# A change to a kernel

A Trainium2 kernel in raw Bass. Each change is traced through the code before it is run; then its result is given, and at the end why.

## The inputs

From the reference program:

~~~python
kernel_name = 'mk_gnn_resnorm_d4_gnn_r8_68a773'
~~~

The reference program's inputs, by name, type and shape:

~~~text
x: float32 [6250, 128]
src: int32 [106250]
dst: int32 [106250]
edge_type_8: int32 [106250]
edge_weight: float32 [106250]
L0_gnn_coef1: float32 [8, 4]
L0_gnn_bases1: float32 [4, 128, 128]
L0_gnn_loopw1: float32 [128, 128]
L0_gnn_bias1: float32 [128]
L0_gnn_coef2: float32 [8, 4]
L0_gnn_bases2: float32 [4, 128, 128]
L0_gnn_loopw2: float32 [128, 128]
L0_gnn_bias2: float32 [128]
L0_gnn_coef3: float32 [8, 4]
L0_gnn_bases3: float32 [4, 128, 128]
L0_gnn_loopw3: float32 [128, 128]
L0_gnn_bias3: float32 [128]
L1_gnn_W: float32 [128, 256]
L1_gnn_b: float32 [128]
L2_gnn_w1: float32 [8, 128, 128]
L2_gnn_sl1: float32 [128, 128]
L2_gnn_b1: float32 [128]
L2_gnn_w2: float32 [8, 128, 128]
L2_gnn_sl2: float32 [128, 128]
L2_gnn_b2: float32 [128]
L3_gnn_W: float32 [128, 256]
L3_gnn_b: float32 [128]
~~~

## The kernel

This version passes the check below. Parts that the changes do not touch are left out, as marked.

~~~python
import concourse.bass as bass
from concourse import mybir
from contextlib import ExitStack
F32 = mybir.dt.float32
BF16 = mybir.dt.bfloat16
U8 = mybir.dt.uint8
I32 = mybir.dt.int32
ALU = mybir.AluOpType
ACT = mybir.ActivationFunctionType
AX = mybir.AxisListType
DVE = mybir.EngineType.DVE
SP = mybir.EngineType.SP
D = 128
N_NODES = 6250
# ... lines 15 to 17 left out
WIN = 16
KEYS = WIN * N_RELS
HALF = 8
RING = 2 * HALF
BLOCKS = 8
BLOCK = 104
TILES = BLOCKS * BLOCK
TURNS = TILES // RING
QUAD = 4
QUADS = TURNS // QUAD
# ... lines 28 to 37 left out
MAX_PASSES = -(-N_NODES // WIN)
# ... lines 39 to 43 left out
OCTS = D // SPAN
LOWS = -(-N_NODES // OCTS)
COLS = OCTS * LOWS
PER_OCT = 2675
OCT_SHIFT = 19
assert all(n * PER_OCT >> OCT_SHIFT == n // LOWS for n in range(N_NODES))
# ... lines 50 to 62 left out
HALVES = FILLS // 4
# ... lines 64 to 67 left out
PIECE = 448
# ... lines 69 to 78 left out
NATURAL = KEYS + LOWS
# ... lines 80 to 101 left out
def edge_passes(eng, P, more, before, turn, opened=None, moved=None):
    with eng.If(more > 0):
        with eng.Fori(0, more) as p:
            if opened:
                opened(p)
            with eng.Fori(0, TURNS) as i:
                turn(i, eng.snap(P * (before * TURNS) + p * TURNS + i))
            if moved:
                moved(p)
def edge_chunks(nc, eng, P, more, before, turn, round_end, step, last, lag):
    def rounds(c):
        start = eng.value_load(round_end[0:1, bass.ds(c, 1)], min_val=0, max_val=TURNS)
        end = eng.value_load(round_end[0:1, bass.ds(c + 1, 1)], min_val=0, max_val=TURNS)
        with eng.If(start < end):
            with eng.Fori(0, end - start) as n:
                i = nc.s_assert_within(start + n, min_val=0, max_val=TURNS - 1,
                                       skip_runtime_bounds_check_because="rounds before end, which is TURNS at most")
                turn(i, eng.snap(P * (before * TURNS) + more * TURNS + i))
# ... lines 120 to 126 left out
    for c in range(CHUNKS, last):
        step(c, c % 2, c // 2, None)
def extra_slices(eng, more_slices, run, after=None):
# ... lines 130 to 134 left out
def is_chunk(c):
    return type(c) is not int or 0 <= c < CHUNKS
def range_of(c):
    return [c in chunks for chunks in RANGE_CHUNKS].index(True)
def blocks_of(c):
    return -(-LAST // D) if type(c) is int and c == CHUNKS - 1 else SUB
# ... lines 141 to 144 left out
def build(nc, x, x_cols, src, src_cols, dst, etype, weight_cols, coefs, bases, loops, rel_ws, mean_ws, biases, mean_biases, out):
    with ExitStack() as ctx:
        def sb(name, shape, dt=F32):
            return ctx.enter_context(nc.sbuf_tensor(name, shape, dt))
        def bank(name):
            return ctx.enter_context(nc.psum_tensor(name, [128, 512], F32))
# ... lines 151 to 155 left out
        adjacency, adjacency_more = ([nc.dram_tensor(name + of, (NP * COLS,), dt, kind="Internal").ap()
                                      for of, dt in (("_w", F32), ("_n", BF16))] for name in ("adjacency", "adjacency_more"))
# ... lines 158 to 161 left out
        bulk = sb("bulk", [D, 3 * RING * D + 3 * D * LANES])
        rows_in = bulk[:, 0:RING * D].rearrange("p (s d) -> p s d", d=D)
        onehot = bulk[:, RING * D:2 * RING * D].rearrange("p (s n) -> p s n", n=KEYS)
        sums = bulk[:, 2 * RING * D:3 * RING * D].rearrange("p (h r t v) -> p h r t v", h=2, r=N_RELS, v=WIN)
        scratch = bulk[:, 3 * RING * D:3 * RING * D + 3 * D * LANES]
# ... lines 167 to 175 left out
        kept_from = 8 * LOWS + 8 * D + 8 * LOWS
        def pairs(at, first, n, many):
            return [at[:, first + f * 2 * n:first + (f + 1) * 2 * n].rearrange("p (w n) -> p w n", w=2) for f in range(many)]
        low_hots = pairs(scratch, 0, LOWS, 4) + pairs(spare, 0, LOWS, 4)
        row_hots = pairs(scratch, 8 * LOWS, D, 4) + pairs(spare, 8 * LOWS, D, 1) + pairs(scratch, kept_from, D, 3)
        low_marks, row_marks = ([hots[f].rearrange("p w n -> p (w n)").bitcast(BF16)[:, h * 2 * n:(h + 1) * 2 * n]
                                 .rearrange("p (w n) -> p w n", w=2) for h in range(2) for f in range(4)]
                                for hots, n in ((low_hots, LOWS), (row_hots, D)))
        staged_w = [scratch[:, 8 * LOWS + 8 * D + s * 4 * LOWS:8 * LOWS + 8 * D + (s + 1) * 4 * LOWS] for s in range(2)]
        staged = [staged_w, [at[:, 0:2 * LOWS].bitcast(BF16) for at in staged_w]]
        dst_i, type_i, next_i = (scratch[0:BLOCK, n * BLOCKS * D:(n + 1) * BLOCKS * D].bitcast(I32)
# ... lines 187 to 189 left out
        srcT_i = sb("srcT_i", [D, TILES + RING], I32)
        low = sb("low", [BLOCK, BLOCKS])
        high = sb("high", [BLOCK, BLOCKS])
        span = sb("span", [BLOCK, 1])
        keyT = sb("keyT", [D, TILES])
        first_window = sb("first_window", [1, TILES], I32)
# ... lines 196 to 198 left out
        tile_i = sb("tile_i", [BLOCK, BLOCKS], I32)
        tile_round = sb("tile_round", [BLOCK, BLOCKS])
        chunk_end = sb("chunk_end", [BLOCK, CHUNKS])
        begun = sb("begun", [BLOCK, CHUNKS, BLOCKS])
        begun_last = sb("begun_last", [BLOCK, CHUNKS])
# ... lines 204 to 209 left out
        unsorted = sb("unsorted", [BLOCK, 1])
        above = sb("above", [D, D])
        counts = sb("counts", [D, LANES])
        through = sb("through", [D, LANES])
# ... lines 214 to 247 left out
        dst_f, type_f = (hT[0:BLOCK, n * BLOCKS * D:(n + 1) * BLOCKS * D].rearrange("p (c e) -> p c e", e=D) for n in range(2))
# ... lines 249 to 252 left out
            (spare, N_RELS * 4),
            (basis[:, :, :, :].rearrange("p n b d -> p (n b d)"), 3 * N_BASES * 2),
            (keyT[:, :], TILES * 2 // D),
            (srcT_i[:, 0:TILES], TILES * 2 // D))]
        assert sum(blocks for _, blocks in part_homes) >= 2 * DST_BLOCKS
        def x_part(k, n, end):
            at = k * DST_BLOCKS + n
            for home, blocks in part_homes:
                if at < blocks:
                    return home[:, at * D:(at + end - n) * D]
                at -= blocks
        def part_groups():
            cuts, at = {0, 4, DST_BLOCKS}, 0
            for _, blocks in part_homes:
                at += blocks
                cuts |= {at - k * DST_BLOCKS for k in range(2)}
            cuts = sorted(n for n in cuts if 0 <= n <= DST_BLOCKS)
            return list(zip(cuts, cuts[1:]))
        PART_GROUPS = part_groups()
        y = sb("y", [D, 2, CHUNK])
        rows = sb("rows", [D, 2, SUB, D])
        stats = sb("stats", [128, 2, SUB, 6])
        mv = sb("mv", [128, 2, SUB, 2])
        std = sb("std", [128, 2, SUB])
# ... lines 277 to 287 stand in the diff
        weights_in, late_weights_in = sem("weights_in"), sem("late_weights_in")
        dve_step = sem("dve_step")
        key_set, low_set = sem("key_set"), sem("low_set")
        turned_in = sem("turned_in")
        tables_set = sem("tables_set")
        row_read = sem("row_read")
        passes_set = sem("passes_set")
        gathered = [sem(f"gathered{s}") for s in range(RING)]
        lend_set = sem("lend_set")
        lent_in, lent_landed, lent_placed = sem("lent_in"), sem("lent_landed"), sem("lent_placed")
        onehot_ready = [sem(f"onehot_ready{q}") for q in range(4)]
        summed = [sem(f"summed{q}") for q in range(4)]
        evacuated = [sem(f"evacuated{q}") for q in range(4)]
        messaged = [sem(f"messaged{h}") for h in range(2)]
        added = sem("added")
        pass_moved = sem("pass_moved")
        waits_passed = sem("waits_passed")
        lanes_set = sem("lanes_set")
        pass_opened = sem("pass_opened")
        steps_in, wgt_in, edges_out, weights_turned, weights_kept, weights_out = (
            sem("steps_in"), sem("wgt_in"), sem("edges_out"), sem("weights_turned"), sem("weights_kept"), sem("weights_out"))
        steps_marked, steps_counted, counts_set, counts_summed, need_set, need_turned = (
            sem("steps_marked"), sem("steps_counted"), sem("counts_set"), sem("counts_summed"), sem("need_set"), sem("need_turned"))
        slices_set, at_set = sem("slices_set"), sem("at_set")
# ... lines 312 to 314 left out
        hots_made, filled, fill_kept = sem("hots_made"), sem("filled"), sem("fill_kept")
# ... lines 316 to 325 left out
        acc_lin, acc_set = sem("acc_lin"), sem("acc_set")
# ... lines 327 to 339 left out
        GATHER_PASS = 16 * TURNS
        def count(P, p, layers_before, i):
            return P * (layers_before * TURNS) + p * TURNS + i
        rows_from = [x] + [tables[(l - 1) % 2] for l in range(1, len(LAYERS))]
        def gathers(s):
            return GATHER_PASS - 16 * QUADS if s == RING - 1 else GATHER_PASS
        def apart(eng):
            eng.sem_inc(waits_passed, 1)
        def store(eng, l, c, j):
            eng.wait_ge(rows_ready, c + (l * CHUNKS + 5))
            if 1 < l < len(LAYERS) - 1 and type(c) is int and c == CHUNKS - 1:
# ... lines 351 to 354 left out
            elif type(c) is int and c == CHUNKS - 1:
# ... lines 356 to 363 left out
        def _(sp):
            block_of = "(c p e) -> p c e"
            sp.dma_start(dst_i, dst.rearrange(block_of, p=BLOCK, e=D)).then_inc(dst_in, 16)
            sp.dma_start(srcT_i[:, :], src_cols).then_inc(src_in, 16)
            sp.dma_start(lend_at[:, :].rearrange("o (n e) -> o n e", e=D),
                         src[0:TILES * D].rearrange("(n o e) -> o n e", o=QUAD * RING, e=D)[QUAD * RING - 1:QUAD * RING, :, :]).then_inc(lent_in, 16)
            sp.dma_start(type_i, etype.rearrange(block_of, p=BLOCK, e=D)).then_inc(type_in, 16)
# ... lines 371 to 374 left out
            def fetch(l, n, K):
# ... lines 376 to 378 left out
                for first in range(0, D, LOADED):
                    _, offsets = nc.values_load_multi_w_load_instructions(
                        lend_at[0:1, n * D + first:n * D + first + LOADED], engines=[SP], min_val=0, max_val=(N_NODES - 1) * ROW_BYTES,
                        skip_runtime_bounds_check_because="sources are numbers of nodes")
# ... lines 383 to 385 left out
            def place(n, K):
# ... lines 387 to 390 left out
                sp.dma_start(rows_in[:, RING - 1, :], lent[:, n % 2, :]).then_inc(lent_placed, 16)
            def reaching(flat, first, end):
                return bass.AP(tensor=flat.tensor, offset=flat.offset + first * STEP, ap=[[STEP, end - first], [1, D]])
            def table_part(n):
                def part_of(rows_of, parts, k):
                    return rows_of * k // parts, rows_of * (k + 1) // parts
                first, end = part_of(STEPS + 1, QUADS, n)
                sp.dma_start(edge_rows[first:end, 0:D].bitcast(I32), reaching(src, first, end)).then_inc(edges_out, 16)
                first, end = part_of(WHOLE, QUADS, n)
                sp.dma_start(edge_rows[first:end, D:2 * D].bitcast(I32), reaching(dst, first, end)).then_inc(edges_out, 16)
                if n >= WEIGHTS_FROM:
                    sp.wait_ge(weights_out, 32)
                    first, end = part_of(WHOLE, QUADS - WEIGHTS_FROM, n - WEIGHTS_FROM)
# ... lines 404 to 443 left out
            for l, layer in enumerate(LAYERS):
# ... lines 445 to 450 left out
                for h in range(2):
                    sp.wait_ge(messaged[h], sp.snap(P * (REL_BEFORE[l] * TURNS) + 1))
# ... lines 453 to 464 left out
        def _(pool):
# ... lines 466 to 468 left out
            nc.gpsimd.iota(iota[:, 0:KEYS].rearrange("p (r v) -> p r v", v=WIN), [[1, N_RELS], [N_RELS, WIN]],
                           base=0, channel_multiplier=0, allow_small_or_imprecise_dtypes=True).then_inc(consts_set, 1)
            nc.gpsimd.iota(iota[:, KEYS:NATURAL], [[1, LOWS]], base=0, channel_multiplier=0,
# ... lines 472 to 477 left out
            nc.gpsimd.iota(tile_i[:, :], [[BLOCK, BLOCKS]], base=0, channel_multiplier=1).then_inc(consts_set, 1)
# ... lines 479 to 486 left out
            pool.sem_inc(lists_lowered, 1)
# ... lines 488 to 496 left out
            def gather_again(n, built, passed):
# ... lines 498 to 512 left out
                pool.sem_inc(lists_lowered, 1)
            for l, layer in enumerate(LAYERS):
# ... lines 515 to 526 left out
                with pool.Fori(0, P) as p:
                    pool.sem_inc(pass_opened, 1)
# ... lines 529 to 532 left out
                    for i in range(TURNS):
                        for h in range(2):
                            pool.wait_ge(summed[2 * h + 1], k + (i + 1))
                            apart(pool)
                            for s in range(HALF * h, HALF * (h + 1)):
                                if s == RING - 1 and i % QUAD == QUAD - 1:
                                    continue
                                nc.gpsimd.indirect_dma_start(
                                    out=rows_in[:, s, :], out_offset=None, in_=rows_of[:, :],
                                    in_offset=bass.IndirectOffsetOnAxis(ap=srcT_i[:, i * RING + s:i * RING + s + 1], axis=0),
                                ).then_inc(gathered[s], 16)
                    with pool.If(p < more):
                        pool.wait_ge(summed[3], count(P, p, r, TURNS) + 1)
                        apart(pool)
                        for h in range(2):
                            pool.inc_swdge_sem(gathered[HALF * h:HALF * (h + 1)], [gathers(s) for s in range(HALF * h, HALF * (h + 1))],
                                               mode="sub")
                if l == 0:
                    pool.wait_ge(at_set, 1)
                    pool.wait_ge(edges_out, 16 * (3 * QUADS - WEIGHTS_FROM) + 32)
                    gather_lists()
        @block.scalar
        def _(act):
            act.sem_inc(evacuated[2], 1)
            act.sem_inc(evacuated[3], 1)
# ... lines 558 to 564 stand in the diff
            act.wait_ge(consts_set, 3)
            act.activation(std[:, 0, 0:1], eps[:, 0:1], ACT.Sqrt)
            act.dma_start(loop_w[:, :, :], loops).then_inc(weights_in, 16)
            act.dma_start(bias[:, :], biases).then_inc(weights_in, 16)
            act.dma_start(coef_row[:, :], coefs).then_inc(weights_in, 16)
            act.dma_start(basis[:, :, :, :], bases).then_inc(weights_in, 16)
            act.dma_start(weightT, weight_cols).then_inc(wgt_in, 16)
            act.dma_start(step_i[:, :].unsqueeze(2), dst.rearrange("(p c s) -> p c s", c=STEP_COLS, s=STEP)[:, :, 0:1],
                          allow_slow_non_contiguous=True).then_inc(steps_in, 16)
            most, row_of = (BLOCKS - 1) * BLOCK * D, D * (BLOCK - 1)
            act.dma_start(next_i[:, 0:BLOCKS - 1, :], dst[1:1 + most].rearrange("(c p e) -> p c e", p=BLOCK, e=D)).then_inc(steps_in, 16)
            act.dma_start(next_i[0:BLOCK - 1, BLOCKS - 1, :], dst[1 + most:1 + most + row_of].rearrange("(p e) -> p e", e=D))\
               .then_inc(steps_in, 16)
            act.dma_start(next_i[BLOCK - 1:BLOCK, BLOCKS - 1, 0:D - 1], dst[1 + most + row_of:TILES * D].rearrange("(o e) -> o e", o=1))\
               .then_inc(steps_in, 16)
            act.dma_start(next_i[BLOCK - 1:BLOCK, BLOCKS - 1, D - 1:D], dst[TILES * D - 1:TILES * D].rearrange("(o e) -> o e", o=1))\
               .then_inc(steps_in, 16)
            for b in range(2):
                act.wait_ge(turned_in, b + 2)
                act.activation(keyT[:, b * 4 * BLOCK:(b + 1) * 4 * BLOCK], SUM[b][:, 0:4 * BLOCK], ACT.Copy).then_inc(tables_set, 1)
            act.wait_ge(turned_in, 4)
            act.activation(coef[:, :, :, :].rearrange("p n r b -> p (n r b)"), AGG[:, 0:3 * N_RELS * N_BASES],
                           ACT.Copy).then_inc(tables_set, 1)
# ... lines 588 to 590 left out
            def keep_x(stage, c, bank):
                act.wait_ge(back_turned, c + (stage * CHUNKS + 5))
                act.activation(xT[:, held(c)], bank[:, 0:blocks_of(c) * D], ACT.Copy).then_inc(x_kept, 1)
            def start_acc(layer, c, j):
                act.wait_ge(acc_lin, c + (REL_BEFORE[LAYERS.index(layer)] * CHUNKS + 1))
                at = cols(c) if layer is LAYERS[0] else held(c)
                act.activation(acc[:, at], LIN[j % 2][:, 0:at.size], ACT.Identity,
                               bias=bias[:, layer["lin"]:layer["lin"] + 1]).then_inc(acc_set, 1)
            def keep_weights():
                act.wait_ge(lanes_set, 3)
                act.dma_start(edge_rows[WHOLE:STEPS + 1, D:2 * D].bitcast(I32), far_i[:, :]).then_inc(edges_out, 16)
                act.dma_start(edge_rows[WHOLE:STEPS + 1, 2 * D:3 * D], ones[0:REACH, :]).then_inc(edges_out, 16)
                for n, (first, end) in enumerate(WEIGHT_ROUNDS):
                    act.wait_ge(weights_turned, n + 1)
                    act.activation(weight_rows[:, first:end, :].rearrange("p b e -> p (b e)"), AGG[:, 0:(end - first) * D],
                                   ACT.Copy).then_inc(weights_kept, 1)
                act.wait_ge(weights_kept, 2)
                full = TILES // D
                act.dma_start(weight_flat[0:full * D * D].rearrange("(b t e) -> t b e", t=D, e=D), weight_rows[:, 0:full, :])\
                   .then_inc(weights_out, 16)
                act.dma_start(weight_flat[full * D * D:TILES * D].rearrange("(t e) -> t e", e=D),
                              weight_rows[0:TILES - full * D, full, :]).then_inc(weights_out, 16)
            def keep_lists(n):
                for turn_of, (t, first, end) in enumerate(ROUND_GROUPS):
                    act.wait_ge(list_turned, n * LIST_ROUNDS + (turn_of + 1))
                    apart(act)
                    act.activation((low_key, row_key, weight_of)[t][:, first * D:end * D],
                                   DENSE[turn_of % 4][:, 0:(end - first) * D], ACT.Copy).then_inc(list_kept, 1)
            def keep_fill(m, matrix, H, at, f):
                s = f // 2
                if f % 2 == 0:
                    act.wait_ge(a_out[s], H * 16 + 16)
# ... lines 623 to 631 stand in the diff
            def build_again(m, B):
                with act.Fori(0, HALVES) as at:
                    H = act.snap(B * HALVES + at)
                    for f in range(4):
                        keep_fill(m, adjacency_more[m], H, at, f)
            act.wait_ge(passes_set, 1)
            act.wait_ge(round_ends_set, 1)
            P = act.value_load(passes[0:1, 0:1], min_val=1, max_val=MAX_PASSES)
            more = act.value_load(passes[0:1, 1:2], min_val=0, max_val=MAX_PASSES - 1)
            more_slices = None
            for l, layer in enumerate(LAYERS):
                rel = layer["kind"] == REL
                r = REL_BEFORE[l]
                if rel:
                    chunk_loop(act, lambda c, j, n: start_acc(layer, c, j))
                    if l == 1:
                        keep_lists(0)
                    def evacuate_half(h, k, between=None):
                        act.wait_ge(messaged[h], k + 1)
                        for q in (2 * h, 2 * h + 1):
                            act.wait_ge(summed[q], k + 1 + q % 2)
                            act.activation(
                                sums[:, h, :, 4 * (q % 2):4 * (q % 2) + 4, :].rearrange("p r t v -> p t r v"),
                                SUM[q % 2][:, :].rearrange("p (t r v) -> p t r v", t=4, v=WIN),
                                ACT.Copy).then_inc(evacuated[q], 1)
# ... lines 657 to 661 left out
                    def evacuate_filling(i, k):
                        m, part_of = layer["fills"]
                        for h in range(2):
                            at = act.snap(i * 2 + (part_of * 2 * TURNS + h))
                            H = act.snap(at + (more_slices + 1) * HALVES) if m else at
                            evacuate_half(h, k, lambda f: keep_fill(m, adjacency[m], H, at, f))
                            for f in (2, 3):
                                keep_fill(m, adjacency[m], H, at, f)
# ... lines 670 to 684 left out
                if not layer["norm"]:
                    def rows_out(c, j, n, end):
                        if l == 0 and type(c) is int and c == 0:
                            keep_weights()
                        if is_chunk(c - 1):
                            act.wait_ge(y_ready, c + r * CHUNKS)
                            apart(act)
                            act.activation(hT[:, held(c - 1)], y[:, 1 - j, 0:blocks_of(c - 1) * D], ACT.Copy).then_inc(y_kept, 1)
# ... lines 693 to 695 left out
                            act.activation(rows[:, 1 - j, 0:held_by, :].rearrange("p k d -> p (k d)"), LIN[1 - j][:, 0:held_by * D],
                                           ACT.Copy).then_inc(rows_ready, 1)
# ... lines 698 to 716 left out
                def keep_own(c, j):
                    act.wait_ge(turned, c + (l * CHUNKS + 3))
                    act.wait_ge(rows_ready, c + (l * CHUNKS + 3))
                    act.activation(y[:, j, 0:blocks_of(c) * D], OWN[:, 0:blocks_of(c) * D], ACT.Copy).then_inc(own_kept, 1)
                def norm_step(c, j, n, end):
# ... lines 722 to 725 left out
                    if is_chunk(c - 3):
                        if not rel:
                            store(act, l, c - 3, 1 - j)
                        else:
                            act.wait_ge(rows_ready, c + (l * CHUNKS + 2))
                            held_by = blocks_of(c - 3)
                            act.activation(hT[:, held(c - 3)], rows[:, 1 - j, 0:held_by, :].rearrange("p k d -> p (k d)"),
                                           ACT.Copy).then_inc(x_rows_kept, 1)
                        if not last_layer:
                            keep_x(n_norm, c - 3, AGG)
                    if not rel and is_chunk(c - 2):
                        normalise(c - 2, j)
                if rel:
                    edge_passes(act, P, more, r, evacuate)
                    edge_chunks(nc, act, P, more, r, evacuate_filling, round_end, norm_step, CHUNKS + 3, LAG)
                else:
                    for c in range(CHUNKS + 3):
                        norm_step(c, c % 2, None, None)
        @block.tensor
        def _(pe):
            for q in (1, 3):
                pe.sem_inc(summed[q], 1)
            pe.sem_inc(lent_placed, 1)
            for h in range(2):
                pe.sem_inc(messaged[h], 1)
            pe.sem_inc(filled, 8)
            pe.sem_inc(a_multiplied, A_BUFS)
            pe.sem_inc(degrees_turned, 1)
            pe.sem_inc(turned, 2)
            pe.sem_inc(back_turned, 4)
            pe.wait_ge(consts_set, 7)
# ... lines 757 to 763 stand in the diff
            pe.wait_ge(key_set, 1)
            for b in range(2):
                for c in range(4):
                    last = nc.tensor.transpose(SUM[b][:, c * BLOCK:(c + 1) * BLOCK], type_f[:, 4 * b + c, :],
                                               ident[0:BLOCK, 0:BLOCK])
                last.then_inc(turned_in, 1)
            pe.wait_ge(passes_set, 1)
            pe.wait_ge(weights_in, 16 * 4)
            nc.tensor.matmul(AGG[:, 0:3 * N_RELS * N_BASES], ones[0:1, :], coef_row[:, :],
                             start=True, stop=True).then_inc(turned_in, 1)
            def back(layer, c, j, end):
                n = NORM_BEFORE[LAYERS.index(layer)]
                pe.wait_ge(rows_ready, c + (LAYERS.index(layer) * CHUNKS + 5))
# ... lines 777 to 783 stand in the diff
                    last = nc.tensor.transpose(AGG[:, s * D:(s + 1) * D], rows[:, j, s, :], ident[:, :])
                last.then_inc(back_turned, 1)
                if layer["kind"] == REL:
                    pe.wait_ge(x_kept, c + (n * CHUNKS + 3))
                    apart(pe)
            def own(layer, c, j):
                r = REL_BEFORE[LAYERS.index(layer)]
                pe.wait_ge(acc_set, c + (r * CHUNKS + 1))
                at = cols(c) if layer is LAYERS[0] else held(c)
                nc.tensor.matmul(LIN[j % 2][:, 0:at.size], loop_w[:, layer["lin"], :],
                                 nodes[layer["src"]][:, at], start=True, stop=True).then_inc(acc_lin, 1)
            def turn_lists(n):
                pe.wait_ge(keys_ready, n + 1)
                apart(pe)
                for turn_of, (t, first, end) in enumerate(ROUND_GROUPS):
                    if turn_of >= 4:
                        pe.wait_ge(list_kept, n * LIST_ROUNDS + (turn_of - 3))
                        apart(pe)
                    for g in range(first, end):
                        last = nc.tensor.transpose(DENSE[turn_of % 4][:, (g - first) * D:(g - first + 1) * D],
                                                   landed_f[:, g, t, :], ident[:, :])
                    last.then_inc(list_turned, 1)
                pe.wait_ge(list_kept, n * LIST_ROUNDS + LIST_ROUNDS)
                apart(pe)
            def fill(H, f, weighted, h=0):
                pe.wait_ge(hots_made, H * 4 + (f + 1))
                apart(pe)
                pe.wait_ge(fill_kept, H * 4 + (f + 1))
                apart(pe)
# ... lines 813 to 819 stand in the diff
                    H = pe.snap(B * HALVES + at)
                    for f in range(4):
                        fill(H, f, weighted)
            def multiply(pass_of, own_pass, m, between=None):
                T = pe.snap(pass_of * A_TILES)
                banks = pe.snap(pass_of * PIECES)
                for r, (a, b) in enumerate(RANGES):
                    for n in range(DST_BLOCKS):
                        t = r * DST_BLOCKS + n
                        if n == 0:
                            if r:
                                turn_degrees(pass_of, m, r - 1, between)
                        bufs = len(a_landed[m])
                        pe.wait_ge(a_landed[m][t % bufs], pe.snap(own_pass * (16 * A_TILES // bufs) + (16 * (t // bufs) + 16)))
                        apart(pe)
                        if m and r == 0:
                            pe.wait_ge(parts_set, [n < end for _, end in PART_GROUPS].index(True) + 1)
                        x_of = (x_part(0, n, n + 1), x_part(1, n, n + 1), x_least[:, n, :]) if m else (x_rows[:, n, :],)
                        for k, x_k in enumerate(x_of):
                            for s in range(b - a):
                                if n == 0 and k == 0:
                                    pe.wait_ge(range_kept, banks + (RANGES[r - 1][0] + s + 2 if r else 1))
                                    apart(pe)
                                last = nc.tensor.matmul(DENSE[s][:, 0:PIECE], x_k, (a_in, n_in)[m][t % bufs][:, s * PIECE:(s + 1) * PIECE],
                                                        start=(n == 0 and k == 0), stop=(n == DST_BLOCKS - 1 and k == len(x_of) - 1))
                        last.then_inc(a_multiplied, 1)
# ... lines 846 to 848 left out
            def turn_degrees(pass_of, m, r, main):
# ... lines 850 to 855 left out
                for k in range((RANGES[r][1] - RANGES[r][0]) * PIECE // D):
                    last = nc.tensor.matmul(LIN[0][:, k:k + 1], a_sum[:, k * D:(k + 1) * D], ones[:, 0:1], start=True, stop=True)
                last.then_inc(degrees_turned, 1)
            pe.wait_ge(round_ends_found, 1)
            pe.wait_ge(tables_set, 3)
            nc.tensor.matmul(AGG[0:CHUNKS, 0:BLOCK], begun_last[:, :], ident[0:BLOCK, 0:BLOCK],
                             start=True, stop=True).then_inc(round_ends_in, 1)
            pe.wait_ge(chunk_rounds_found, 1)
            nc.tensor.matmul(AGG[0:1, 0:CHUNKS], chunk_round[:, :], ident[0:CHUNKS, 0:CHUNKS],
# ... lines 865 to 869 left out
            for l, layer in enumerate(LAYERS):
                rel = layer["kind"] == REL
                r = REL_BEFORE[l]
                if rel:
# ... lines 874 to 888 left out
                    if layer["lin"] < 3:
                        W = mix_w
                        pe.wait_ge(part, layer["lin"] + 1)
                    else:
                        W = rel_w[:, layer["lin"] - 3, :, :]
# ... lines 894 to 897 left out
                    def messages_filling(i, k):
                        m, part_of = layer["fills"]
                        at = pe.snap(i * 2 + part_of * 2 * TURNS)
                        first = pe.snap(at + (more_slices + 1) * HALVES) if m else at
                        def between(h, f):
                            fill(first + h, f, m == 0, h)
                        messages(i, k, between)
                    def messages(i, k, between=None):
                        gathers_there = pe.snap((i * 3 + 2) // QUAD * 16 + (gathers(RING - 1) * r + 16))
                        lent_there = pe.snap((k + 1) // QUAD * 16 + 1)
                        for h in range(2):
                            for q in (2 * h, 2 * h + 1):
                                pe.wait_ge(onehot_ready[q], k + 1)
                                pe.wait_ge(evacuated[(q + 2) % 4], k + 1)
                                for t in range(4):
                                    if 4 * q + t < RING - 1:
                                        pe.wait_ge(gathered[4 * q + t], i * 16 + (GATHER_PASS * r + 16))
                                    else:
                                        pe.wait_ge(gathered[4 * q + t], gathers_there)
                                        pe.wait_ge(lent_placed, lent_there)
                                    last = nc.tensor.matmul(SUM[q % 2][:, t * KEYS:(t + 1) * KEYS], rows_in[:, 4 * q + t, :],
                                                            onehot[:, 4 * q + t, :], start=True, stop=True)
                                last.then_inc(summed[q], 1)
                                if between:
# ... lines 922 to 928 stand in the diff
                                last = nc.tensor.matmul(MSG[h][:, 0:HALF * WIN], W[:, n, :],
                                                        sums[:, h, n, :, :].rearrange("p t v -> p (t v)"),
                                                        start=(n == 0), stop=(n == N_RELS - 1))
                            last.then_inc(messaged[h], 1)
                            if between:
                                between(h, 3)
                else:
                    pe.wait_ge(x_kept, 2 + CHUNKS * NORM_BEFORE[l])
                    pe.wait_ge(rows_ready, 4 + CHUNKS * l)
                    pe.wait_ge(x_rows_kept, 2 + CHUNKS * (layer["mean"] + 1))
                    pe.wait_ge(folded, 3)
                    m = layer["mean"]
                    if m == 0:
                        more_slices = slices_of(pe)
                    first = pe.snap((more_slices + 1) * m)
                def mix_sums(c, j):
                    pe.wait_ge(range_kept, pe.snap((first + more_slices) * PIECES + (RANGES[range_of(c)][1] + 1)))
                    apart(pe)
                    if c:
                        pe.wait_ge(combined, m * CHUNKS + c)
                    pe.wait_ge(share_set, m * len(RANGES) + range_of(c) + 1)
                    for s in range(blocks_of(c)):
                        nc.tensor.matmul(OWN[:, s * D:(s + 1) * D], ones_bf[:, :], bias_parts[:, m * D:(m + 1) * D],
# ... lines 952 to 954 left out
                        last = nc.tensor.matmul(LIN[j][:, s * D:(s + 1) * D], acc[:, at:at + D], mean_wT[:, m, 1, :],
                                                start=True, stop=True)
                    last.then_inc(turned, 1)
                def turn(c, j):
                    pe.wait_ge(y_ready, c + (r * CHUNKS + 1))
                    pe.wait_ge(rows_ready, c + (l * CHUNKS + 3))
                    for s in range(blocks_of(c)):
                        last = nc.tensor.transpose(LIN[j][:, s * D:(s + 1) * D], y[:, j, s * D:(s + 1) * D], ident[:, :])
                    last.then_inc(turned, 1)
                def turn_weights():
                    pe.wait_ge(wgt_in, 16)
                    for n, (first, end) in enumerate(WEIGHT_ROUNDS):
                        if n:
                            pe.wait_ge(weights_kept, n)
                        for b in range(first, end):
                            tiles = min(D, TILES - b * D)
                            last = nc.tensor.transpose(AGG[0:tiles, (b - first) * D:(b - first + 1) * D],
                                                       weightT[:, b * D:b * D + tiles], ident[:, :])
                        last.then_inc(weights_turned, 1)
                def mark_steps():
                    pe.wait_ge(steps_marked, 1)
                    pe.wait_ge(weights_kept, 2)
                    for c in range(STEP_COLS):
                        nc.tensor.matmul(AGG[:, 0:LANES], lane_hot[:, c, :], group_hot[:, c, 0:LANES],
                                         start=(c == 0), stop=(c == STEP_COLS - 1))
                    nc.tensor.matmul(AGG[:, 32:33], ones[0:BLOCK, :], unsorted[:, :], start=True, stop=True).then_inc(steps_counted, 1)
                    pe.wait_ge(counts_set, 1)
                    nc.tensor.matmul(AGG[:, 64:64 + LANES], above[:, :], counts[:, :], start=True, stop=True)
                    nc.tensor.matmul(AGG[:, 96:96 + LANES], ones[:, :], counts[:, :], start=True, stop=True).then_inc(counts_summed, 1)
                    pe.wait_ge(need_set, 1)
                    nc.tensor.matmul(AGG[0:1, 128:256], need[:, :], ident[:, :], start=True, stop=True).then_inc(need_turned, 1)
                def rel_step(c, j, n, end):
# ... lines 987 to 990 left out
                    if l == 0 and type(c) is int and c < 2:
# ... lines 992 to 1015 left out
        def _(dve):
# ... lines 1017 to 1019 left out
                ins.then_inc(dve_step, 1)
                dve.wait_ge(dve_step, steps_done[0])
            dve.sem_inc(added, RING)
            dve.sem_inc(rows_ready, 4)
            dve.sem_inc(a_counted, A_BUFS)
            dve.sem_inc(range_kept, 1)
            dve.sem_inc(degrees_kept, 1)
            flat = "p c e -> p (c e)"
            dve.wait_ge(dst_in, 16)
            link(nc.vector.tensor_copy(dst_f[:, :, :], dst_i[:, :, :]))
            link(nc.vector.tensor_reduce(low[:, :], dst_f[:, :, :], AX.X, ALU.min))
            link(nc.vector.scalar_tensor_tensor(type_f[:, :, :].rearrange(flat), dst_f[:, :, :].rearrange(flat), FAR,
                                                dst_f[:, :, :].rearrange(flat), ALU.is_lt, ALU.mult))
            link(nc.vector.tensor_reduce(high[:, :], type_f[:, :, :], AX.X, ALU.max))
            link(nc.vector.tensor_tensor(high[:, :], high[:, :], low[:, :], ALU.subtract))
            link(nc.vector.tensor_reduce(span[:, :], high[:, :], AX.X, ALU.max))
            nc.vector.tensor_scalar(low[:, :], low[:, :], float(NP - WIN), None, ALU.min).then_inc(low_set, 1)
            dve.wait_ge(low_set, 1)
            for c in range(BLOCKS):
                ins = nc.vector.tensor_scalar(dst_f[:, c, :], dst_f[:, c, :], low[:, c:c + 1], None, ALU.subtract)
            link(ins)
            dve.wait_ge(turned_in, 1)
            link(nc.vector.tensor_reduce(span_row[:, 0:1], LIN[0][0:1, 0:BLOCK], AX.X, ALU.max))
            for n, more in enumerate((WIN, 0)):
# ... lines 1044 to 1050 stand in the diff
            dve.wait_ge(lent_in, 16)
            nc.vector.tensor_scalar(lend_at[:, :], lend_at[:, :], float(ROW_BYTES), None, ALU.mult).then_inc(lend_set, 1)
            dve.wait_ge(type_in, 16)
            link(nc.vector.tensor_copy(type_f[:, :, :], type_i[:, :, :]))
            nc.vector.scalar_tensor_tensor(type_f[:, :, :].rearrange(flat), dst_f[:, :, :].rearrange(flat), float(N_RELS),
                                           type_f[:, :, :].rearrange(flat), ALU.mult, ALU.add).then_inc(key_set, 1)
            dve.wait_ge(consts_set, 10)
            link(nc.vector.tensor_scalar(tile_i[:, :], tile_i[:, :], RING.bit_length() - 1, None, ALU.logical_shift_right))
            link(nc.vector.tensor_scalar(tile_round[:, :], tile_i[:, :], 1.0, None, ALU.add))
            each = [BLOCK, CHUNKS, BLOCKS]
            link(nc.vector.tensor_tensor(begun[:, :, :], low[:, :].unsqueeze(1).broadcast_to(each),
                                         chunk_end[:, :].unsqueeze(2).broadcast_to(each), ALU.is_lt))
            link(nc.vector.tensor_tensor(begun[:, :, :], begun[:, :, :], tile_round[:, :].unsqueeze(1).broadcast_to(each),
                                         ALU.mult))
            nc.vector.tensor_reduce(begun_last[:, :], begun[:, :, :], AX.X, ALU.max).then_inc(round_ends_found, 1)
            dve.wait_ge(round_ends_in, 1)
            nc.vector.tensor_reduce(chunk_round[:, :], AGG[0:CHUNKS, 0:BLOCK], AX.X, ALU.max).then_inc(chunk_rounds_found, 1)
            dve.wait_ge(round_ends_in, 2)
            nc.vector.tensor_copy(round_end[:, 1:CHUNKS + 1], AGG[0:1, 0:CHUNKS]).then_inc(round_ends_set, 1)
            dve.wait_ge(round_ends_set, 1)
            dve.wait_ge(passes_set, 1)
            dve.wait_ge(row_read, 1)
            dve.wait_ge(lanes_set, 2)
            P = dve.value_load(passes[0:1, 0:1], min_val=1, max_val=MAX_PASSES)
            more = dve.value_load(passes[0:1, 1:2], min_val=0, max_val=MAX_PASSES - 1)
            more_slices = None
            for l, layer in enumerate(LAYERS):
# ... lines 1078 to 1094 left out
                if rel:
                    link(nc.vector.tensor_copy(IOTA[:, 0:NATURAL + D], iota[:, :]))
                    link(nc.vector.tensor_copy(window[:, :], first_window[:, :]))
# ... lines 1098 to 1113 left out
                def onehots(h, i, k):
                    dve.wait_ge(summed[2 * h + 1], k + 1)
                    each = [D, 4, KEYS]
                    for q in (2 * h, 2 * h + 1):
                        nc.vector.tensor_tensor(onehot[:, 4 * q:4 * q + 4, :], IOTA[:, 0:KEYS].unsqueeze(1).broadcast_to(each),
                                                keyT[:, bass.ds(i * RING + 4 * q, 4)].unsqueeze(2).broadcast_to(each),
                                                ALU.is_equal).then_inc(onehot_ready[q], 1)
                def adds(h, i, k):
                    _, starts = nc.values_load_multi_w_load_instructions(
                        window[0:1, bass.ds(i * RING + HALF * h, HALF)], engines=[DVE], min_val=0, max_val=NP - WIN,
                        skip_runtime_bounds_check_because="starts are destinations, held to NP - WIN on the chip")
                    dve.wait_ge(messaged[h], k + 2)
                    for s in range(HALF):
                        dve.wait_ge(added, k * RING + (RING + HALF * h + s))
                        at = bass.ds(starts[s], WIN)
                        nc.vector.tensor_tensor(acc[:, at], MSG[h][:, s * WIN:(s + 1) * WIN], acc[:, at],
                                                ALU.add).then_inc(added, 1)
# ... lines 1131 to 1148 left out
                def place_windows():
                    dve.wait_ge(steps_counted, 1)
                    link(nc.vector.tensor_copy(counts[:, :], AGG[:, 0:LANES]))
                    link(nc.vector.tensor_scalar(in_order[:, 0:1], AGG[:, 32:33], 0.5, None, ALU.is_lt))
                    nc.vector.tensor_scalar(in_order[:, 1:2], AGG[:, 32:33], 0.5, float(STEPS), ALU.is_ge, ALU.mult).then_inc(counts_set, 1)
                    dve.wait_ge(counts_summed, 1)
                    link(nc.vector.tensor_copy(begin[:, :], AGG[:, 96:96 + LANES]))
# ... lines 1156 to 1158 left out
                    link(nc.vector.tensor_tensor(begin[:, :], through[:, :], AGG[:, 64:64 + LANES], ALU.add))
# ... lines 1160 to 1167 left out
                    link(nc.vector.tensor_reduce(need_row[:, :], AGG[0:1, 128:256], AX.X, ALU.max))
# ... lines 1169 to 1174 left out
                def key_lists(n):
                    done = dve.snap(n * 4) if type(n) is not int else n * 4
                    if type(n) is not int:
                        dve.wait_ge(lists_lowered, n)
                        apart(dve)
                    dve.wait_ge(lists_in, 16 * LANES if type(n) is int else 2 * 16 * LANES)
# ... lines 1181 to 1187 left out
                    nc.vector.scalar_tensor_tensor(landed_f[:, :, 0, :], octant, -float(LOWS), source, ALU.mult, ALU.add).then_inc(list_step, 1)
# ... lines 1189 to 1192 left out
                def hots(H, at, weighted, h=None):
                    for f in range(4):
                        dve.wait_ge(filled, H * 4 + (f + (5 if h is None else 1)))
                        apart(dve)
                        w, f = at * 8 + 2 * f, (h or 0) * 4 + f
                        each = [D, 2, LOWS]
# ... lines 1199 to 1213 left out
                def count_in(pass_of, own_pass, between=None):
                    T = dve.snap(pass_of * A_TILES)
                    bufs = len(a_landed[m])
                    for r, (a, b) in enumerate(RANGES):
# ... lines 1218 to 1244 left out
                        for s in range(b - a):
                            at = slice((a + s) * PIECE, (a + s + 1) * PIECE)
                            nc.vector.tensor_tensor(acc[:, at], DENSE[s][:, 0:PIECE], acc[:, at], ALU.add).then_inc(range_kept, 1)
# ... lines 1248 to 1251 left out
                        of = slice(a * PIECE // D, b * PIECE // D)
                        nc.vector.tensor_tensor(degrees[:, of], LIN[0][:, 0:wide // D], degrees[:, of], ALU.add).then_inc(degrees_kept, 1)
                        if between:
                            dve.wait_ge(degrees_kept, dve.snap(pass_of * len(RANGES) + (r + 2)))
                            apart(dve)
                            nc.vector.tensor_scalar(share[:, of], degrees[:, of], 1.0, None, ALU.max).then_inc(share_step, 1)
                            dve.wait_ge(share_step, m * len(RANGES) + r + 1)
                            nc.vector.reciprocal(share[:, of], share[:, of]).then_inc(share_set, 1)
                if rel:
                    def fill_at(i, h):
                        of, part_of = layer["fills"]
                        at = dve.snap(i * 2 + (part_of * 2 * TURNS + h))
                        hots(dve.snap(at + (more_slices + 1) * HALVES) if of else at, at, of == 0, h)
                    def opened(p):
                        onehots(0, 0, dve.snap(count(P, p, r, 0)))
                        if layer["fills"] and p is more:
                            fill_at(0, 0)
                        dve.wait_ge(acc_set, 2 + CHUNKS * (r + 1))
                    def turn(i, k, filling=False):
# ... lines 1271 to 1274 left out
                        with dve.If(i < TURNS - 1):
                            following = nc.s_assert_within(i + 1, min_val=1, max_val=TURNS - 1,
# ... lines 1277 to 1283 left out
                    def moved(p):
                        nc.vector.tensor_scalar(window[:, :], window[:, :], float(WIN), float(NP - WIN),
# ... lines 1286 to 1320 left out
                def columns(c, j, end):
                    dve.wait_ge(added, P * (r * TILES) + more * TILES + end * RING + RING)
                    dve.wait_ge(turned, c + (l * CHUNKS + 1))
                    if not layer["norm"] and not (type(c) is int and c < 2):
# ... lines 1325 to 1330 left out
                        ins = nc.vector.scalar_tensor_tensor(new, acc[:, at], 0.0, nodes[layer["add"][0]][:, at], ALU.max, ALU.add)
# ... lines 1332 to 1334 left out
                            ins = nc.vector.tensor_tensor(new, new, nodes[layer["add"][1]][:, at], ALU.add)
# ... lines 1336 to 1363 left out
                def rel_step(c, j, n, end):
                    if is_chunk(c):
                        columns(c, j, end)
                    if l == 0 and type(c) is int and c < 2:
# ... lines 1368 to 1415 left out
def kernel(x, src, dst, edge_type_8, edge_weight,
# ... lines 1417 to 1431 left out
    sources = _np.concatenate([sources, sources[0:RING * D]])
# ... lines 1433 to 1456 left out
~~~

## The check

Each version is built for the chip and then run in the instruction-level simulator with its race detector on. The run must end, and the outputs must be finite and agree with the reference within bounds. A version can fail by a data race, a semaphore race, a deadlock, NaN or inf, wrong values, a read of memory that it has not written, or a refusal by the build. The simulator fills memory that was never written with NaN and refuses most reads of bytes that still belong to an earlier tile.

## Change 1, to the kernel above

~~~diff
--- before.py
+++ after.py
@@ -277,11 +277,14 @@
         rstd = sb("rstd", [128, 2, SUB])
         shift = sb("shift", [128, 2, SUB])
         SUM = [bank("sum0"), bank("sum1")]
-        MSG = [bank("msg0"), bank("msg1")]
+        MIXED = bank("mixed")
+        MSG = [MIXED[:, h * HALF * WIN:(h + 1) * HALF * WIN] for h in range(2)]
         LIN = [bank("lin0"), bank("lin1")]
         IOTA = bank("iota_ps")
         AGG = bank("agg")
-        DENSE = [SUM[0], SUM[1], MSG[0], MSG[1]]
+        FILL = [AGG, bank("fill1")]
+        SEAM = [MIXED, FILL[1]]
+        DENSE = SUM + SEAM
         OWN = IOTA
         consts_set = sem("consts_set")
         src_in, dst_in, type_in = sem("src_in"), sem("dst_in"), sem("type_in")
@@ -558,7 +561,7 @@
             act.sem_inc(acc_set, 2)
             act.sem_inc(x_kept, 2)
             act.sem_inc(x_rows_kept, 2)
-            act.sem_inc(fill_kept, 1)
+            act.sem_inc(fill_kept, 2)
             for j in range(2):
                 act.sem_inc(rows_dma[j], 16)
                 act.sem_inc(a_out[j], 16)
@@ -623,9 +626,9 @@
                     apart(act)
                 act.wait_ge(filled, H * 4 + (f + 9))
                 apart(act)
-                act.activation(staged[m][s][:, f % 2 * 2 * LOWS:(f % 2 + 1) * 2 * LOWS], AGG[:, 0:2 * LOWS], ACT.Copy).then_inc(fill_kept, 1)
+                act.activation(staged[m][s][:, f % 2 * 2 * LOWS:(f % 2 + 1) * 2 * LOWS], FILL[f % 2][:, 0:2 * LOWS], ACT.Copy).then_inc(fill_kept, 1)
                 if f % 2:
-                    act.wait_ge(fill_kept, H * 4 + (f + 2))
+                    act.wait_ge(fill_kept, H * 4 + (f + 3))
                     apart(act)
                     act.dma_start(matrix.rearrange("(w p n) -> p w n", p=D, n=LOWS)[:, bass.ds(at * 8 + 4 * s, 4), :],
                                   staged[m][s].rearrange("p (w n) -> p w n", w=4)).then_inc(a_out[s], 16)
@@ -757,7 +760,7 @@
             pe.wait_ge(low_set, 1)
             for b in range(2):
                 for c in range(4):
-                    nc.tensor.matmul(MSG[b][0:1, c * BLOCK:(c + 1) * BLOCK], low[:, 4 * b + c:4 * b + c + 1],
+                    nc.tensor.matmul(SEAM[b][0:1, c * BLOCK:(c + 1) * BLOCK], low[:, 4 * b + c:4 * b + c + 1],
                                      ident[0:BLOCK, 0:BLOCK], start=True, stop=True)
             nc.tensor.matmul(LIN[0][0:1, 0:BLOCK], span[:, :], ident[0:BLOCK, 0:BLOCK],
                              start=True, stop=True).then_inc(turned_in, 1)
@@ -777,7 +780,7 @@
                 pe.wait_ge(x_kept, c + (n * CHUNKS + 2))
                 if layer["kind"] == REL:
                     m, part_of = layer["fills"]
-                    kept = (TURNS if end is None else end) * 8 + (part_of * 8 * TURNS + 1)
+                    kept = (TURNS if end is None else end) * 8 + (part_of * 8 * TURNS + 2)
                     pe.wait_ge(fill_kept, pe.snap(kept + (more_slices + 1) * FILLS) if m else kept)
                     apart(pe)
                 for s in range(blocks_of(c)):
@@ -813,7 +816,7 @@
                 for w in range(2):
                     b = h * 4 + f
                     row, of = (row_hots[b], low_hots[b]) if weighted else (row_marks[b], low_marks[b])
-                    last = nc.tensor.matmul(AGG[:, w * LOWS:(w + 1) * LOWS], row[:, w, :], of[:, w, :], start=True, stop=True)
+                    last = nc.tensor.matmul(FILL[f % 2][:, w * LOWS:(w + 1) * LOWS], row[:, w, :], of[:, w, :], start=True, stop=True)
                 last.then_inc(filled, 1)
             def build_again(B, weighted):
                 with pe.Fori(0, HALVES) as at:
@@ -922,7 +925,7 @@
                                     between(h, q % 2)
                             for q in (2 * h, 2 * h + 1):
                                 pe.wait_ge(evacuated[q], k + 1 + h)
-                            pe.wait_ge(added, k * RING + HALF * h + HALF)
+                            pe.wait_ge(added, k * RING + (HALF * h + RING))
                             for n in range(N_RELS):
                                 if between and n == N_RELS // 2:
                                     between(h, 2)
@@ -1044,7 +1047,7 @@
                 ins = nc.vector.tensor_scalar(span_i[:, n:n + 1], span_row[:, 0:1], float(more), None, ALU.add)
             link(ins)
             for b in range(2):
-                ins = nc.vector.tensor_copy(first_window[:, b * 4 * BLOCK:(b + 1) * 4 * BLOCK], MSG[b][0:1, 0:4 * BLOCK])
+                ins = nc.vector.tensor_copy(first_window[:, b * 4 * BLOCK:(b + 1) * 4 * BLOCK], SEAM[b][0:1, 0:4 * BLOCK])
             ins.then_inc(row_read, 1)
             nc.vector.tensor_scalar(passes[:, :], span_i[:, :], WIN.bit_length() - 1, None,
                                     ALU.logical_shift_right).then_inc(passes_set, 1)
~~~

### Trace

1. The hunks in order.
- Banks: `MSG` becomes two slices of a new bank `MIXED`. `FILL = [AGG, bank("fill1")]`, `SEAM = [MIXED, FILL[1]]` and `DENSE = SUM + SEAM` are new.
- ACT start: `fill_kept` is pre-incremented by 2 instead of 1.
- `keep_fill`: reads `FILL[f % 2]`; the wait before the store goes from `f + 2` to `f + 3`.
- PE start: the `low` transposes go to `SEAM[b]`.
- `back`: the `fill_kept` target ends in `+ 2`.
- `fill`: writes `FILL[f % 2]`.
- `messages`: the `added` wait goes from `k*RING + HALF*h + HALF` to `k*RING + HALF*h + RING`.
- DVE: `first_window` is copied from `SEAM[b]`.

2. Space and shapes. The banks were SUM×2, MSG×2, LIN×2, IOTA, AGG: 8. They are now SUM×2, MIXED, LIN×2, IOTA, AGG, fill1: 8 of 8. `HALF*WIN` is 8·16 = 128, so the slices are columns 0..127 and 128..255 of MIXED. `MSG[h][:, 0:HALF * WIN]` and `MSG[h][:, s * WIN:(s + 1) * WIN]` (s at most 7) stay inside 128 columns. The divisor constants 2675 and 19 give LOWS = 196, so a fill occupies 392 of 512 columns. PE writes and ACT or DVE reads PSUM; all are legal.

3. Can PE write one half of MIXED while DVE reads the other? The Trainium skill's PSUM page says a TensorE write against a VectorE read in one bank and quadrant collides even at disjoint columns. `added` starts at RING = 16. Turn k = 0, h = 0: PE waits for 16, met at the start. DVE `adds(0)` waits `messaged[0] >= 2`, that is, the first real increment, and brings `added` to 24. Then h = 1 waits for 0 + 8 + 16 = 24, so MSG[1] is written only after every read of MSG[0]. DVE brings it to 32. Turn k = 1, h = 0 waits for 16 + 16 = 32: all reads of MSG[1] are done. At k = 400, h = 1 the target is 6424, which is 16 + 6400 + 8. Each group of matmuls is therefore alone in the bank, and the changed wait closes this.

4. Do the accumulation groups disturb each other? `start=(n == 0)` on one half clears the bits of the whole bank, per the same page, but not the data. The relation matmuls of h = 0 all precede those of h = 1 on PE, and its values are consumed by then. The fill issued at `n == N_RELS // 2` goes to AGG or fill1, not MIXED, so an open group keeps its bits.

5. Does the tighter `added` wait make a cycle? PE at h = 1, turn k, needs `adds(0, k)`, which needs `messaged[0]` of the same turn, issued earlier on PE. `onehots` for the next turn's h = 0 wait `summed[1] >= k + 2`, incremented by the sums of turn k, h = 0, before this wait. `onehots` for h = 1 wait `summed[3]`, incremented before the h = 1 relation matmuls. The body of DVE `turn` is partly left out, so each possible predecessor of `adds(0, k)` is tested instead. `hots` for H = 2i + 1 wait for `filled` of H = 2i − 1, the previous turn. `hots` for H = 2i + 2 wait for `filled` of H = 2i, whose last fill is `between(h, 3)` directly after `messaged[0]`. None needs an h = 1 message of turn k.
At a chunk's end, `columns` waits for `added` through `end * RING + RING`, so DVE must have issued both halves of all earlier turns before its step. ACT's `evacuate_half` waits `messaged[h] >= k + 1`, the previous turn. No cycle appears.

6. Is the two-deep fill buffer counted rightly? PE waits `fill_kept >= H*4 + f + 1`. With 2 given in advance, that means H*4 + f − 1 real keeps, which is every fill through number f − 2. H = 0: f = 0 needs 1, f = 1 needs 2, both met; f = 2 needs 3, the first real keep, of FILL[0]; f = 3 needs 4, the keep of FILL[1]. H = 1, f = 0 needs 5, the third keep, again FILL[0]. Four fills per H keep the parity over H. For a large H, say 103, f = 1: the target is 414, real 412, and the fill number is 413, preceded in its bank by 411, which is the 412th keep. The write is ordered after the last read of that bank.
ACT's side waits `filled >= H*4 + f + 9` with 8 in advance, so exactly fill f has finished. The pair of keeps before the store: f = 1 waits 4, which is two real keeps, its own included; f = 3 waits 6, which is four. So no store leaves with an unwritten half.

7. AGG is also the target of `back`. It waits for `end*8 + part_of*8*TURNS + 2`: two H per turn, four fills each, 8 per turn, plus the 2 in advance. For end = 1 and part 0 this is 10, eight real keeps, all that were issued. After the transposes `x_kept` reaches `c + n*CHUNKS + 3` before PE leaves `back`, so the next fill does not meet the ACT read of AGG in `keep_x`.

8. fill1 is also `DENSE[3]`. Could `multiply` write it while ACT still reads a fill? The last `back` of a filling layer takes `end` None, hence all TURNS, and requires every keep of that layer. That precedes the mean layer on PE. For slices built again, `multiply` waits `a_landed`, which comes from a load of a matrix that ACT stored after its `fill_kept` wait; the SP lines that tie the load to `a_out` are left out. In the other direction, a fill after `multiply` waits `hots_made`, set by DVE instructions behind its reads of DENSE, and the VectorE queue is strict FIFO; `mix_sums` waits `range_kept` too.
`turn_lists` writes `DENSE[turn_of % 4]` and leaves only when all `list_kept` increments are in, so a following message or fill finds MIXED and fill1 free. Before it, `keys_ready` stands behind DVE work, and with n = 0 no fill has yet been issued, because the lists are gathered at the end of layer 0.

9. The start. PE writes row 0 of MIXED and of fill1, columns 0..415, each chunk with its own `start=True`. These carry no increment, but the LIN[0] matmul after them does, and matmuls complete in order. DVE waits `turned_in >= 1` before both copies. The next PE writes to these banks stand behind `pe.wait_ge(passes_set, 1)`, set by a DVE instruction issued after the copies. Closed.

10. Were any old counts missed? Every printed use of `fill_kept` moved: initial 2, `f + 3`, and `+ 2`; PE's own `f + 1` is meant to stay. Uses in left-out lines cannot be judged. Old readers of `fill` in AGG are replaced in `keep_fill` alone.

11. Weighing. The riskiest new access is the matmul into one half of MIXED beside DVE's reads of the other half; `pe.wait_ge(added, k * RING + (HALF * h + RING))` closes it. The second is fill f into the bank of fill f − 2, closed by PE's wait `fill_kept >= H*4 + f + 1`, with 2 given in advance. What remains open is the unprinted load ordering for rebuilt slices. The forecast is that the version passes.

Verdict before the run: it passes the check (chance of passing: 85 in 100).

### Result

The version passed the check. It also gave the right result on a Trainium2 chip.

## Why change 1 passed

A near version failed with a data race:

~~~text
PsumBankConflict: PSUM bank conflict (core 0): PE WRITE(mixed) and the earlier DVE READ(mixed) both use PSUM bank 2, partitions 0-31, and nothing orders them: the earlier instruction is DVE instruction #76 and engine PE is only synchronized with DVE instructions through #69.
Prior Instruction I-74803 : DVE TensorTensor out=[dt.float32@acc_set:R[DVE_tmp_74806][[6656, 128], [1, 16]]] in=[dt.float32@mixed_set+96:[[512, 128], [1, 16]], dt.float32@acc_set:R[DVE_tmp_74806][[6656, 128], [1, 16]]] op=AluOpType.add  update:S[added]++1
[cut]
~~~

From that version to this one:

~~~diff
--- before.py
+++ after.py
@@ -284,6 +284,6 @@
         AGG = bank("agg")
         FILL = [AGG, bank("fill1")]
-        DENSE = [SUM[0], SUM[1], MIXED, FILL[1]]
         SEAM = [MIXED, FILL[1]]
+        DENSE = SUM + SEAM
         OWN = IOTA
         consts_set = sem("consts_set")
@@ -926,5 +926,5 @@
                             for q in (2 * h, 2 * h + 1):
                                 pe.wait_ge(evacuated[q], k + 1 + h)
-                            pe.wait_ge(added, k * RING + HALF * h + HALF)
+                            pe.wait_ge(added, k * RING + (HALF * h + RING))
                             for n in range(N_RELS):
                                 if between and n == N_RELS // 2:
~~~

`MSG[0]` and `MSG[1]` now share the bank `MIXED`, so PE may write one half only after DVE has read the other. Disjoint columns do not help: the Trainium skill's PSUM page says a TensorE write and a VectorE access in one bank and quadrant collide. That rule, with the message, decides the case.

The line that keeps it right is `pe.wait_ge(added, k * RING + (HALF * h + RING))`. `added` starts at 16. At k = 0, h = 1 the target is 24, reached only after all eight adds that read `MSG[0]`. At k = 1, h = 0 it is 32, after all adds of turn 0.

The near version waited for `k * RING + HALF * h + HALF`. At k = 0, h = 1 that is 16, already true. In general it covered the adds only through the same half of the previous turn. That was enough while each half had its own bank.

Its message names DVE I-74803, an add reading `mixed_set+96`. That is column 6 · 16, so s = 6 of `MSG[0]`. PE was synchronized with DVE only through #69, short of that add, #76. The PE writer is not printed; the h = 1 relation matmul of the same turn fits, since the h = 0 one of the next turn already waited for all eight adds of `MSG[0]`. The other differing hunk, `DENSE = SUM + SEAM`, gives the same four banks and is inert.

The trace in hindsight. The forecast was right. Step 3 decided it: the targets 16, 24, 32 and 6424 recount correctly and order every relation matmul in `MIXED` after the other half's reads. Step 5 supports it by finding no cycle.

One false phrase is in step 6: "every fill through number f − 2". The H*4 + f − 1 real keeps cover fills through number H*4 + f − 2; the worked trips there (414, 412, 411) are right.

Step 8 rested on left-out lines: the caller that passes `end` as None, the layers that have fills, and the SP loads after `a_out`. Step 5 tested the hidden body of `turn` by cases. The run leaves no race or deadlock reported on the paths it executed, and the chip gave the right result.

To carry over. When two PSUM tensors that had a bank each become column halves of one bank, check that the writer of each half waits for the last read of the other half, not only of its own. Recount that wait from the semaphore's initial value, then check that the tighter wait closes no cycle.
